# A change to a kernel

A Trainium2 kernel in Tile. Each change is traced through the code before it is run; then its result is given, and at the end why.

## The kernel

This version passes the check below. Parts that the changes do not touch are left out, as marked.

~~~python
import heapq
from contextlib import ExitStack
import numpy as np
import concourse.bass as bass
import concourse.tile as tile
from concourse import mybir
from concourse._compat import with_exitstack
F32 = mybir.dt.float32
FR = mybir.dt.float32r
BF = mybir.dt.bfloat16
F8 = mybir.dt.float8e4
AF = mybir.ActivationFunctionType
ALU = mybir.AluOpType
AX = mybir.AxisListType
PSUM = bass.MemoryType.PSUM
DRAM = bass.MemoryType.DRAM
MAGIC = 12582912.0
EPS = 1e-5
CFG = {
    "a": 17509.3,
    "a2": 9932.1,
    "a3": 18519.2,
# ... lines 23 to 56 left out
RINGS = {
    "xt": 2, "ct": 2, "cv": 2, "ln": 1, "R": 1, "RR": 1, "X": 1, "va": 3, "xd": 3, "qk": 4,
    "pS": 1, "pT": 1, "P": 5, "pa": 1, "U": 2, "N": 1, "xr": 1, "RB": 1, "x1": 4, "l2": 1,
    "xq": 1, "xqT": 2, "pf": 3, "z0": 2, "z1": 1, "hl": 2, "y": 1, "yq": 2, "ot": 1,
}
class Plan:
    LAT = {"pe": 0.2, "act": 0.2, "dve": 0.15, "pool": 0.15, "sp": 0.0}
    TABLE = 1.28
    DMA = (0.45, 0.65, 1.3)
    TURN = 0.1
    COLD = 0.1
    MODE = {"full": 0, "fast": 0, "half": 1, "cols": 2}
    def __init__(self, nc, rings, cfg):
        self.nc = nc
        self.free = dict.fromkeys(("pe", "act", "dve", "pool", "sp", "dma"), 0.0)
        self.port = {"dve": 0.0, "pool": 0.0}
        self.slots = {k: [0.0] * n for k, n in rings.items()}
        self.marks = {}
        self.tasks = []
        self.cfg = cfg
        self.now = 0.0
        self.done = 0.0
        self.eng = None
        self.table = None
        self.mode = 0
        self.locked = False
        self.tail = 0
    def put(self, ring, n=1):
        for _ in range(n):
            heapq.heappush(self.slots[ring], self.now)
    def mark(self, *key):
        self.marks[key] = self.now
    def add(self, name, gen):
        self.tasks.append([self.cfg[name], 0.0, None, gen, name, 0.0, None, 0.0])
    def step(self, t):
        self.now = max(t[1], t[7] + self.LAT[t[6]]) if t[6] else t[1]
# ... lines 93 to 123 left out
    def start(self, t, e):
        r = t[2]
        s = max(t[1], self.free[e])
        if t[6]:
            s = max(s, t[7] + (self.LAT[t[6]] if t[6] != e else 0.0))
        k = r[2] if len(r) > 2 else None
        if e == "pe":
            turn = self.MODE[k or "full"] != self.mode
            if turn:
                s = max(s, self.free[e] + self.TURN)
            if k in ("half", "fast") and (turn or s > self.free[e] + 0.1):
                s += self.COLD
        elif e == "pool":
            s = max(s, self.port["dve"])
        elif k == "port":
            s = max(s, self.port["pool"])
        return s
    def run(self):
        for t in list(self.tasks):
# ... lines 143 to 195 left out
):
    nc = tc.nc
    NB, C, T = x.shape
    NI = wgt.shape[1] // 128
    const = ctx.enter_context(tc.tile_pool(name="const", bufs=1))
    wts = ctx.enter_context(tc.tile_pool(name="wts", bufs=1))
    xp = ctx.enter_context(tc.tile_pool(name="xp", bufs=2))
    rp = ctx.enter_context(tc.tile_pool(name="rp", bufs=1))
    sp = ctx.enter_context(tc.tile_pool(name="sp", bufs=1))
    pp = ctx.enter_context(tc.tile_pool(name="pp", bufs=RINGS["P"]))
    op = ctx.enter_context(tc.tile_pool(name="op", bufs=1))
    sm = ctx.enter_context(tc.tile_pool(name="sm", bufs=2))
    fp = ctx.enter_context(tc.tile_pool(name="fp", bufs=1))
    ch = ctx.enter_context(tc.tile_pool(name="ch", bufs=2))
    x1p = ctx.enter_context(tc.tile_pool(name="x1p", bufs=RINGS["x1"]))
    dr = ctx.enter_context(tc.tile_pool(name="dr", bufs=3, space=DRAM))
    ps_s = ctx.enter_context(tc.tile_pool(name="ps_s", bufs=1, space=PSUM))
    ps_t = ctx.enter_context(tc.tile_pool(name="ps_t", bufs=1, space=PSUM))
    ps_a = ctx.enter_context(tc.tile_pool(name="ps_a", bufs=1, space=PSUM))
    ps_f = ctx.enter_context(tc.tile_pool(name="ps_f", bufs=3, space=PSUM))
    MHALF = const.tile([128, 1], F32, name="MHALF")
    nc.vector.memset(MHALF, -0.5)
    ones = const.tile([128, 128], F32, name="ones")
    nc.vector.memset(ones, 1.0)
    MAG = const.tile([128, 1], F32, name="MAG")
    nc.vector.memset(MAG, MAGIC)
    NMAG = const.tile([128, 1], F32, name="NMAG")
    nc.vector.memset(NMAG, -MAGIC)
    zeros = const.tile([128, 1], F32, name="zeros")
    nc.vector.memset(zeros, 0.0)
    vas = []
    for i in range(3):
        va = const.tile([128, 4, 8, 32], F32, name=f"va{i}")
        nc.gpsimd.memset(va[:, :, :, 16:32], 1.0)
        vas.append(va)
    qss = [sp.tile([128, 2, T], FR, name=f"qs{i}") for i in range(4)]
    kss = [sp.tile([128, 2, T], FR, name=f"ks{i}") for i in range(4)]
    CW = const.tile([128, 387], F32, name="CW")
    WQ, WK, WVT, BRP, MASK = CW[:, 0:128], CW[:, 128:256], CW[:, 256:384], CW[:, 384:386], CW[:, 386:387]
    CM = const.tile([128, 386], F32, name="CM")
    EYE, WOT, HADF, BVO = CM[:, 0:128], CM[:, 128:256], CM[:, 256:384], CM[:, 384:386]
    ROPE = const.tile([128, 2, T], F32, name="ROPE")
    COS, SIN = ROPE[:, 0, :], ROPE[:, 1, :]
    HAD = const.tile([128, 128], FR, name="HAD")
    BO = const.tile([128, 1], F32, name="BO")
    E = {"pe": nc.tensor, "act": nc.scalar, "dve": nc.vector, "pool": nc.gpsimd}
    WGQ = wts.tile([128, 4, NI * 128], F8, name="WGQ")
    WUQ = wts.tile([128, 4, NI * 128], F8, name="WUQ")
    WDQ = wts.tile([128, NI, 512], F8, name="WDQ")
    SW = const.tile([128, 3], F32, name="SW")
    p = Plan(nc, RINGS, CFG)
    p.tail = NB - 2
    st = [dict() for _ in range(NB)]
    NU = 2 * NB
    def s_const():
        for t, src, k in ((CW, cw, "cw"), (ROPE, rope, "rope"), (CM, cm, "cm")):
            yield "dma", 1.4 if k == "rope" else 0.6
            nc.sync.dma_start(out=t, in_=src)
            p.marks[(k,)] = p.done
        yield "on", "cm"
        yield "act", 0.2
# ... lines 257 to 260 left out
        pb = ps_f.tile([128, 512], F32, name="pf")
        nc.tensor.matmul(pb[:, 0:1], WOT, BVO[:, 0:1], start=True, stop=True)
        yield "dve", 0.1
        nc.vector.tensor_tensor(BO, pb[:, 0:1], BVO[:, 1:2], ALU.add)
        p.put("pf")
        p.mark("bo")
    def s_init():
        yield "on", "cw"
        z = zeros[:, :, None].to_broadcast([128, 2, T])
        for i in range(4):
            yield ("dve", "pool"), (1.13, 1.4), "port"
            E[p.eng].tensor_scalar(kss[i], z, MASK, None, ALU.add)
            p.mark("ks", i)
    SC = const.tile([128, 3], F32, name="SC")
    acc = const.tile([128, 12], F32, name="acc")
    srcs = [
        (wgt.rearrange("(k p) i -> k p i", p=128), WGQ),
        (wut.rearrange("(k p) i -> k p i", p=128), WUQ),
        (wdt.rearrange("(k j p) i -> k p j i", p=128, j=4), WDQ.rearrange("p (k j) i -> p k (j i)", k=4)),
    ]
    WT = {}
    WR = ("z0", "z1", "z0", "y")
    def s_w():
        for n in range(24):
            m, k = divmod(n % 12, 4)
            src = srcs[m][0][k]
            yield "get", WR[n % 4]
            yield "dma", 2.9
            w = fp.tile([128, 2048], F32, name=WR[n % 4], bufs=2 if WR[n % 4] == "z0" else 1)
            nc.sync.dma_start(out=w.rearrange("p (j i) -> p j i", j=4) if m == 2 else w, in_=src)
            WT[n] = w
            p.marks["w", n] = p.done
            p.now = p.done - 2.9
    def s_w1():
# ... lines 295 to 305 left out
        pw = ps_f.tile([128, 512], F32, name="pf")
# ... lines 307 to 315 left out
    def s_w2():
        yield "on", "sw"
        for n in range(12, 24):
            m, k = divmod(n % 12, 4)
            yield "on", "w", n
            yield ("pool", "dve"), (2.7, 1.25)
            w = WT[n]
            E[p.eng].tensor_scalar(w, w, SC[:, m : m + 1], MAGIC, ALU.mult, ALU.add)
            p.mark("w2", n)
    def s_w3():
        for n in range(12, 24):
            yield "on", "w2", n
            yield "dve", 1.2
            w = WT[n]
            nc.vector.tensor_scalar(w, w, MAGIC - 1.0, MAGIC + 1.0, ALU.max, ALU.min)
            p.mark("w3", n)
    def s_w4():
        for n in range(12, 24):
            m, k = divmod(n % 12, 4)
            yield "on", "w3", n
            yield "act", 1.95
            nc.scalar.activation(srcs[m][1][:, k, :], WT.pop(n), AF.Identity, bias=NMAG, saturate=False)
            p.put(WR[n % 4])
            if k == 3:
                p.mark("wr", m)
    def ln_stats(src, g):
        yield "dve", 0.6
        bs = sm.tile([128, 6], F32, name=g + "bs")
        nc.vector.bn_stats(bs, src)
        yield "dve", 0.08
        mv = sm.tile([128, 2], F32, name=g + "mv")
        nc.vector.bn_aggr(mv, bs)
        yield "dve", 0.14
        r = sm.tile([128, 1], F32, name=g + "rstd")
        nc.vector.tensor_scalar(r, mv[:, 1:2], EPS, None, ALU.add)
        yield "pool", 0.52
        r2 = sm.tile([128, 1], F32, name=g + "rstd2")
        nc.gpsimd.tensor_tensor(r2, r, MHALF, ALU.pow)
        yield "dve", 0.2
        nm = sm.tile([128, 1], F32, name=g + "nm")
        nc.vector.tensor_scalar(nm, mv[:, 0:1], r2, -1.0, ALU.mult, ALU.mult)
        return nm, r2
    def s_load():
        for b in range(NB):
# ... lines 360 to 365 left out
            s["x"] = xp.tile([128, T], F32, name="xt")
            nc.sync.dma_start(out=s["x"], in_=x[b])
            yield "dma", 0.73
            s["c"] = xp.tile([128, T], F32, name="ct")
            nc.sync.dma_start(out=s["c"], in_=cx[b])
            p.marks["ld", b] = p.done
    def proj(ps, r, ct, ln):
        for dh in range(2):
            w = bass.ds(64 * r + 32 * dh, 32)
            nc.tensor.matmul(ps[64 * dh + 32 : 64 * dh + 64, :], WK[:, w], ct, start=True, stop=True)
            nc.tensor.matmul(ps[64 * dh : 64 * dh + 32, :], WQ[:, w], ln, start=True, stop=True)
    def s_a():
        for b in range(NB):
# ... lines 379 to 384 left out
            yield "act", 0.59
            ln = xp.tile([128, T], F32, name="ln", bufs=1)
            nc.scalar.activation(ln, xt, AF.Identity, bias=nm, scale=r)
            p.put("xt")
            s["ln"] = ln
            p.mark("ln", b)
    def s_a2():
        for b in range(NB):
# ... lines 393 to 398 left out
            yield "get", "pf"
            yield "pe", 0.98, "cols"
            pr = ps_f.tile([128, 512], F32, name="pf")
            proj(pr, 0, ct, ln)
            yield "get", "R"
            yield "act", 0.585
            R = rp.tile([128, T], F32, name="R")
            nc.scalar.activation(R, pr, AF.Identity, bias=BRP[:, 0:1])
            p.put("pf")
            yield "get", "RR"
            yield "dma", 0.4, 0.56
            RR = rp.tile([128, T], F32, name="RR")
            nc.sync.dma_start(out=RR[0:64, :], in_=R[64:128, :])
            yield "dma", 0.4, 0.56
            nc.sync.dma_start(out=RR[64:128, :], in_=R[0:64, :])
            p.marks["rr", b] = p.done
            yield "get", "pf"
            yield "pe", 0.98, "cols"
            pq = ps_f.tile([128, 512], F32, name="pf")
            proj(pq, 1, ct, ln)
            p.put("ln")
            p.put("ct")
            yield "get", "X"
            yield "act", 0.585
            X = rp.tile([128, 4, T], FR, name="X")
            nc.scalar.activation(X[:, 1, :], pq, AF.Identity, bias=BRP[:, 1:2])
            yield "dve", 0.66
            nc.vector.scalar_tensor_tensor(
                X[:, 3, :], pq, BRP[:, 1:2], X[:, 1, :].bitcast(F32), ALU.add, ALU.subtract
            )
            p.put("pf")
# ... lines 430 to 432 left out
            xd = s["xd"] = dr.tile([8, 128, T], FR, name="xd")
# ... lines 434 to 439 left out
    def s_v():
        for b in range(NB):
# ... lines 442 to 446 left out
            yield "get", "pf"
            yield "pe", 0.94
            pv = ps_f.tile([128, 512], F32, name="pf")
            for kt in range(4):
                nc.tensor.matmul(
                    pv[:, bass.ts(kt, 128)], ct[:, bass.ts(kt, 128)], WVT, start=True, stop=True
                )
            p.put("cv")
            yield "get", "va"
            yield "act", 0.48
            nc.scalar.copy(
                vas[b % 3].rearrange("p k h d -> p (k h) d")[:, :, 0:16],
                pv.rearrange("p (kh d) -> p kh d", d=16),
            )
            p.put("pf")
            p.mark("va", b)
    def s_a3():
        for b in range(NB):
# ... lines 465 to 467 left out
            R, RR, X = s["R"]
# ... lines 469 to 515 left out
    SQ = {}
    def s_mpe():
        for u in range(NU):
# ... lines 519 to 521 left out
            for n in range(8):
# ... lines 523 to 526 left out
                ps = ps_s.tile([128, 2, 512], F32, name="pS")
# ... lines 528 to 532 left out
    def s_mdve():
        for u in range(NU):
            M = sm.tile([128, 16], F32, name="M")
# ... lines 536 to 545 left out
    def s_mfin():
        for u in range(NU):
# ... lines 548 to 552 left out
            M = SQ.pop(u)
# ... lines 554 to 556 left out
            pm = ps_f.tile([128, 512], F32, name="pf")
            nc.tensor.transpose(pm[0:16, 0:128], M, EYE)
            yield "act", 0.2
            mT = sm.tile([16, 2, 128], FR, name="mT")
# ... lines 561 to 565 left out
            md = dr.tile([2, 4, 512], FR, name="md")
# ... lines 567 to 574 left out
    TQ = {}
    def s_epe():
        for u in range(NU):
# ... lines 578 to 580 left out
            for n in range(8):
# ... lines 582 to 585 left out
                ps = ps_t.tile([128, 2, 512], F32, name="pT")
# ... lines 587 to 592 left out
    def s_eact():
        for u in range(NU):
            for n in range(8):
                yield "at", 0.5 * u + n / 16
                yield "get", "P"
                yield "on", "t", u, n
                yield "act", 0.86, "exp"
                P = pp.tile([128, 2, T], F32, name="P")
                nc.scalar.activation(P, TQ[u, n], AF.Exp, scale=0.25)
                TQ[u, n] = P
                p.put("pT")
                p.mark("p", u, n)
    def s_eav():
        for u in range(NU):
            b, hf = divmod(u, 2)
            va = vas[b % 3]
            yield "on", "va", b
            yield "get", "pa"
            for kt in range(4):
                yield "at", 0.5 * u + kt / 8
                yield "on", "p", u, 2 * kt + 1
                yield "pe", 0.98, "cols"
                if kt == 0:
                    av = ps_a.tile([128, 512], F32, name="pav")
                for t in range(2):
                    P = TQ.pop((u, 2 * kt + t))
                    for e in range(2):
                        h = 2 * t + e
                        nc.tensor.matmul(
                            av[32 * h : 32 * h + 32, :],
                            va[:, kt, 4 * hf + h, :],
                            P[:, e],
                            start=(kt == 0),
                            stop=(kt == 3),
                        )
                p.put("P", 2)
            if hf:
                p.put("va")
            TQ[u] = av
            p.mark("av", u)
    def s_u():
        for u in range(NU):
# ... lines 635 to 639 left out
            if hf == 0:
                st[b]["ud"] = dr.tile([2, 128, T], F32, name="ud")
            U = op.tile([128, T], F32, name="U", bufs=2)
# ... lines 643 to 649 left out
    def s_o():
        for b in range(NB):
# ... lines 652 to 657 left out
            sc = sm.tile([128, 32], F32, name="sc")
# ... lines 659 to 662 left out
            N = op.tile([128, T], F32, name="N")
# ... lines 664 to 666 left out
            xr = op.tile([128, T], F32, name="xr")
# ... lines 668 to 671 left out
            rc = sm.tile([128, 32], F32, name="rc")
            nc.vector.reciprocal(rc, sc)
            yield "dma", 0.1
            rd = dr.tile([8, T], F32, name="rd")
# ... lines 676 to 679 left out
            RB = op.tile([128, T], F32, name="RB")
# ... lines 681 to 692 left out
            po = ps_f.tile([128, 512], F32, name="pf")
# ... lines 694 to 696 left out
            x1 = x1p.tile([128, T], F32, name="x1")
# ... lines 698 to 702 left out
    def s_o2():
        for b in range(NB):
# ... lines 705 to 708 left out
            nm, r = yield from ln_stats(x1, "o")
            yield "get", "l2"
            yield "act", 0.59
            l2 = xp.tile([128, T], F32, name="l2", bufs=1)
            nc.scalar.activation(l2, x1, AF.Identity, bias=nm, scale=r)
            yield "dve", 0.6
            ax = sm.tile([128, 1], F32, name="ax")
            nc.vector.tensor_reduce(ax, l2, AX.X, ALU.max, apply_absolute_value=True)
            yield "dve", 0.08
            nc.vector.tensor_scalar(ax, ax, EPS, 1.0 / 128.0, ALU.max, ALU.mult)
            yield "dve", 0.08
            sx = sm.tile([128, 1], F32, name="sx")
            nc.vector.reciprocal(sx, ax)
            yield "get", "xq"
            yield "dve", 0.35, "port"
            nc.vector.tensor_scalar(l2, l2, sx, MAGIC, ALU.mult, ALU.add)
            yield "dve", 0.34, "port"
            xq = xp.tile([128, T], BF, name="xq", bufs=1)
            nc.vector.tensor_scalar(xq, l2, -MAGIC, 127.0, ALU.add, ALU.min)
            p.put("l2")
            yield "get", "xqT"
            yield "dma", 0.5, 1.23
            xqT = fp.tile([128, 4, 128], BF, name="xqT", bufs=2)
            s["xqT"] = xqT
            nc.sync.dma_start_transpose(out=xqT, in_=xq)
            p.now = p.done
            p.put("xq")
            if b == 0:
                yield "on", "sw"
            yield "dve", 0.2
            tk = sm.tile([128, 1], F32, name="tk", bufs=4)
            nc.vector.tensor_scalar(tk, ax, SW[:, 0:1], None, ALU.mult)
            cu = sm.tile([128, 1], F32, name="cu", bufs=4)
            s["tk"], s["cu"] = tk, cu
            nc.vector.tensor_scalar(cu, ax, SW[:, 1:2], (1.0 / np.sqrt(NI * 128)).item(), ALU.mult, ALU.mult)
            p.mark("o", b)
    def ffn_mm(ps, xqT, W, c):
        for k in range(4):
            nc.tensor.matmul(ps, xqT[:, k, :], W[:, k, bass.ts(c, 512)], start=(k == 0), stop=(k == 3))
    F = {}
    def s_gpe():
        for b in range(NB):
            s = st[b]
            yield "at", b
            yield "on", "o", b
            if b == 0:
                yield "on", "wr", 0
            yield "get", "z0"
            for c in range(4):
                yield "get", "pf"
                yield "pe", 0.864
                F["g", b, c] = ps_f.tile([128, 512], F32, name="pf")
                ffn_mm(F["g", b, c], s["xqT"], WGQ, c)
                p.mark("g", b, c)
            p.mark("gm", b)
    def s_gact():
        for b in range(NB):
            s = st[b]
            yield "at", b
            yield "on", "g", b, 1
            for c in range(4):
                yield "on", "g", b, c
                yield "act", 0.585, "silu", c < 3
                if c == 0:
                    s["z"] = fp.tile([128, 2048], F32, name="z0", bufs=2)
                nc.scalar.activation(s["z"][:, bass.ts(c, 512)], F.pop(("g", b, c)), AF.Silu, scale=s["tk"])
                p.put("pf")
                p.mark("gate", b, c)
    def s_upe():
        for b in range(NB):
            s = st[b]
            yield "at", b
            yield "on", "gm", b
            if b == 0:
                yield "on", "wr", 1
            for c in (0, 2, 1, 3):
                yield "get", "pf"
                yield "pe", 0.864
                F["u", b, c] = ps_f.tile([128, 512], F32, name="pf")
                ffn_mm(F["u", b, c], s["xqT"], WUQ, c)
                p.mark("u", b, c)
            p.put("xqT")
    def s_udve():
        for b in range(NB):
            yield "at", b
            for c in (0, 2, 1, 3):
                yield "on", "gate", b, c
                yield "on", "u", b, c
                yield "dve", 0.602
                zc = st[b]["z"][:, bass.ts(c, 512)]
                nc.vector.tensor_tensor(zc, zc, F.pop(("u", b, c)), ALU.mult)
                p.put("pf")
                p.mark("up", b, c)
    def s_bf(hf):
        for b in range(NB):
            yield "at", b
            yield "on", "up", b, 2
            if hf == 0:
                yield "get", "z1"
                st[b]["z1"] = fp.tile([128, 2048], F32, name="z1")
                p.mark("z1", b)
            else:
                yield "on", "z1", b
            src, dst = st[b]["z"], st[b]["z1"]
            yield "on", "up", b, hf
            yield "on", "up", b, hf + 2
            for i, w in enumerate((1024, 512, 256, 128)):
                n = 1024 // w
                a = src.rearrange("p (n x w) -> p n x w", x=2, w=w)
                d = dst.rearrange("p (n x w) -> p n x w", x=2, w=w)
                if n == 1:
                    u = (slice(None), 0, slice(None), slice(512 * hf, 512 * hf + 512))
                else:
                    u = (slice(None), slice(n // 2 * hf, n // 2 * hf + n // 2), slice(None), slice(None))
                av, dv = a[u], d[u]
                ix = lambda v, k: v[:, k] if n == 1 else v[:, :, k]
                for k, o in enumerate((ALU.add, ALU.subtract)):
                    yield ("pool", "dve"), (1.24, 0.602), "port"
                    E[p.eng].tensor_tensor(ix(dv, k), ix(av, 0), ix(av, 1), o)
                if i == 0:
                    p.mark("b0", b, hf)
                    yield "on", "b0", b, 1 - hf
                src, dst = dst, src
            p.mark("bf", b, hf)
            if hf:
                yield "on", "bf", b, 0
                p.put("z1")
    def s_zt():
        for b in range(NB):
            yield "at", b
            for c in range(4):
                yield "on", "bf", b, c // 2
                yield "get", "hl"
                yield "get", "pf"
                yield "pe", 0.44
                ps = ps_f.tile([128, 4, 128], F32, name="pf")
                for i in range(4):
                    nc.tensor.transpose(ps[:, i, :], st[b]["z"][:, bass.ts(4 * c + i, 128)], EYE)
                F["z", b, c] = ps
                p.mark("zt", b, c)
            p.put("z0")
    def s_hi():
        for b in range(NB):
            yield "at", b
            for c in range(4):
                yield "on", "zt", b, c
                yield "act", 0.48
                t = ch.tile([128, 4, 128], FR, name="hi")
                nc.scalar.copy(t, F["z", b, c])
                F["hi", b, c] = t
                p.mark("hi", b, c)
    def s_lo():
        for b in range(NB):
            yield "at", b
            for c in range(4):
                yield "on", "hi", b, c
                yield "dve", 0.602
                t = ch.tile([128, 4, 128], FR, name="lo")
                nc.vector.tensor_tensor(t, F.pop(("z", b, c)), F["hi", b, c].bitcast(F32), ALU.subtract)
                F["lo", b, c] = t
                p.put("pf")
                p.mark("lo", b, c)
    def s_hm():
        for b in range(NB):
            yield "at", b
            for c in range(4):
                yield "on", "lo", b, c
                if c == 0:
                    yield "get", "y"
                yield "get", "pf"
                yield "pe", 0.47, "fast"
                ps = ps_f.tile([128, 4, 128], F32, name="pf")
                h, t = F.pop(("hi", b, c)), F.pop(("lo", b, c))
                nc.tensor.matmul(ps, HAD, h, start=True, stop=False)
                nc.tensor.matmul(ps, HAD, t, start=False, stop=True)
                F["y", b, c] = ps
                p.put("hl")
                p.mark("hm", b, c)
    def s_yv():
        for b in range(NB):
            yield "at", b
            for c in range(4):
                yield "on", "hm", b, c
                yield "act", 0.48
                if c == 0:
                    st[b]["y"] = fp.tile([128, NI, 128], F32, name="y")
                y = st[b]["y"]
                nc.scalar.copy(y[:, 4 * c : 4 * c + 4], F.pop(("y", b, c)))
                p.put("pf")
                p.mark("yv", b, c)
    def s_am():
        for b in range(NB):
            s = st[b]
            yield "at", b
            for h in range(2):
                yield "on", "yv", b, 2 * h + 1
                yield "dve", 1.88
                if h == 0:
                    ya = sm.tile([128, 2, 128], F32, name="ya", bufs=1)
                nc.vector.tensor_reduce(
                    ya[:, h],
                    s["y"][:, 8 * h : 8 * h + 8].rearrange("p j t -> p t j"),
                    AX.X,
                    ALU.max,
                    apply_absolute_value=True,
                )
            yield "get", "pf"
            yield "pe", 0.12
            ps = ps_f.tile([128, 512], F32, name="pf")
            for h in range(2):
                nc.tensor.transpose(ps[:, bass.ts(h, 128)], ya[:, h], EYE)
            yield "dve", 0.33
            yc = sm.tile([128, 1], F32, name="yc", bufs=3)
            yr = sm.tile([128, 1], F32, name="yr", bufs=3)
            nc.vector.tensor_reduce(yc, ps[:, 0:256], AX.X, ALU.max)
            p.put("pf")
            yield "dve", 0.08
            nc.vector.tensor_scalar(yc, yc, s["cu"], EPS, ALU.mult, ALU.max)
            yield "dve", 0.08
            nc.vector.tensor_scalar(yc, yc, 1.0 / 128.0, None, ALU.mult)
            yield "dve", 0.08
            nc.vector.reciprocal(yr, yc)
            yield "dve", 0.08
            nc.vector.tensor_scalar(yr, yr, s["cu"], None, ALU.mult)
            yield "act", 0.27
            yb = sm.tile([128, 128], F32, name="yb", bufs=1)
            nc.scalar.activation(yb, ones, AF.Identity, scale=yr)
            yield "get", "pf"
            yield "pe", 0.06
            pb = ps_f.tile([128, 512], F32, name="pf")
            nc.tensor.transpose(pb[:, 0:128], yb, EYE)
            yield "act", 0.16
            YB = sm.tile([128, 1, 128], F32, name="YB", bufs=1)
            nc.scalar.copy(YB[:, 0], pb[:, 0:128])
            p.put("pf")
            s["yc"], s["YB"] = yc, YB
            p.mark("had", b)
            yield "dve", 0.08
            nc.vector.tensor_scalar(yc, yc, SW[:, 2:3], None, ALU.mult)
    def s_q():
        for b in range(NB):
            yield "at", b
            yield "on", "had", b
            for hf in range(2):
                yield ("pool", "dve"), (2.33, 1.14), "port"
                y = st[b]["y"][:, 8 * hf : 8 * hf + 8]
                E[p.eng].tensor_tensor(y, y, st[b]["YB"].to_broadcast([128, 8, 128]), ALU.mult)
                p.mark("q", b, hf)
    def s_q1():
        for b in range(NB):
            yield "at", b
            for hf in range(2):
                yield "on", "q", b, hf
                yield "act", 1.05
                y = st[b]["y"][:, 8 * hf : 8 * hf + 8]
                nc.scalar.activation(y, y, AF.Identity, bias=MAG)
                p.mark("q1", b, hf)
    def s_q2():
        for b in range(NB):
            s = st[b]
            yield "at", b
            yield "get", "yq"
            for hf in range(2):
                yield "on", "q1", b, hf
                yield "dve", 0.6, "port"
                if hf == 0:
                    s["yq"] = fp.tile([128, NI, 128], BF, name="yq", bufs=RINGS["yq"])
                w = slice(8 * hf, 8 * hf + 8)
                nc.vector.tensor_scalar(s["yq"][:, w], s["y"][:, w], -MAGIC, 127.0, ALU.add, ALU.min)
                p.mark("yq", b, hf)
            p.put("y")
    def s_dn():
        for b in range(NB):
            s = st[b]
            yield "at", b
            yield "on", "yq", b, 0
            if b == 0:
                yield "on", "wr", 2
            yield "get", "pf"
            ps = ps_f.tile([128, 512], F32, name="pf")
            for g in range(4):
                if g == 2:
                    yield "on", "yq", b, 1
                yield "pe", 0.864
                for j in range(4 * g, 4 * g + 4):
                    nc.tensor.matmul(ps, s["yq"][:, j, :], WDQ[:, j, :], start=(j == 0), stop=(j == NI - 1))
            p.put("yq")
            yield "get", "ot"
            yield "dve", 0.66
            ot = op.tile([128, T], F32, name="ot")
            nc.vector.scalar_tensor_tensor(ot, ps, s["yc"], s["x1"], ALU.mult, ALU.add)
            p.put("pf")
            p.put("x1")
            yield "dma", 0.73
            nc.sync.dma_start(out=out[b], in_=ot)
            p.now = p.done
            p.put("ot")
# ... lines 1006 to 1016 left out
_INS = ["x", "cx", "cw", "cm", "wgt", "wut", "wdt", "rope"]
def _layout(i):
    f = np.float32
    a = {k: np.asarray(v) for k, v in i.items()}
    T = a["x"].shape[2]
    def rows(w, d0):
        w = w.reshape(2, 4, 16, -1)[:, :, d0 : d0 + 8].reshape(2, 4, 2, 4, -1)
        return w.transpose(2, 0, 3, 1, 4).reshape(64, -1)
    r = {"x": a["x"], "cx": a["ctx_2048"]}
    wq, wk = (np.concatenate([rows(a["L0_xattn_W" + n], d) for d in (0, 8)]).T for n in "qk")
    bq, bk = a["L0_xattn_bq"], a["L0_xattn_bk"]
    b = [np.stack([rows(z, d).reshape(2, 32) for z in (bq, bk)], 1).reshape(128) for d in (0, 8)]
    mask = np.zeros((128, 1), f)
    mask[[48, 49, 112, 113]] = -1.0
    r["cw"] = np.concatenate([wq, wk, a["L0_xattn_Wv"].T, np.stack(b, 1), mask], 1)
    h = np.ones((1, 1), f)
    while h.shape[0] < 128:
        h = np.block([[h, h], [h, -h]])
    bvo = np.stack([a["L0_xattn_bv"], a["L0_xattn_bo"]], 1)
    r["cm"] = np.concatenate([np.eye(128, dtype=f), a["L0_xattn_Wo"].T, h, bvo], 1)
    r["wgt"] = a["L0_ffn_w_gate"].T
    r["wut"] = a["L0_ffn_w_up"].T
# ... lines 1039 to 1042 left out
    c8 = np.tile(np.repeat(co, 4, 0), (2, 1))
    s8 = np.tile(np.repeat(si, 4, 0), (2, 1))
    r["rope"] = np.stack([np.tile(c8, (4, 1)), np.concatenate([-s8, -s8, s8, s8], 0)], 1)
    return {k: np.ascontiguousarray(r[k], dtype=f) for k in _INS}
def kernel(**inputs):
    import concourse.bacc as _bacc
    import concourse.tile as _tile
    from concourse.bass_utils import run_bass_kernel_spmd as _run
    arrays = _layout(inputs)
    nc = _bacc.Bacc("TRN2", target_bir_lowering=False, num_devices=1)
    args = [nc.dram_tensor(k, v.shape, F32, kind="ExternalInput").ap() for k, v in arrays.items()]
    args.append(nc.dram_tensor("out", arrays["x"].shape, F32, kind="ExternalOutput").ap())
    with _tile.TileContext(nc) as tc:
        xattn_ffn(tc, *args)
    r = _run(nc, [arrays], core_ids=[0])
    return r.results[0]["out"]
~~~

## The check

Each version is built for the chip and then run in the instruction-level simulator with its race detector on. The run must end, and the outputs must be finite and agree with the reference within bounds. A version can fail by a data race, a semaphore race, a deadlock, NaN or inf, wrong values, a read of memory that it has not written, or a refusal by the build. The simulator fills memory that was never written with NaN and refuses most reads of bytes that still belong to an earlier tile. Tile gives a tile its slot at its first write; tiles of one tag take their slots in the order in which the code first writes them, while other ready work may be reordered; a deadlock over slots is found when the kernel is built.

## Change 1, to the kernel above

~~~diff
--- before.py
+++ after.py
@@ -57,12 +57,12 @@
 RINGS = {
     "xt": 2, "ct": 2, "cv": 2, "ln": 1, "R": 1, "RR": 1, "X": 1, "va": 3, "xd": 3, "qk": 4,
     "pS": 1, "pT": 1, "P": 5, "pa": 1, "U": 2, "N": 1, "xr": 1, "RB": 1, "x1": 4, "l2": 1,
-    "xq": 1, "xqT": 2, "pf": 3, "z0": 2, "z1": 1, "hl": 2, "y": 1, "yq": 2, "ot": 1,
+    "xq": 1, "xqT": 2, "pf": 1, "pg": 1, "z0": 2, "z1": 1, "hl": 1, "y": 1, "yq": 2, "ot": 1,
 }
 class Plan:
-    LAT = {"pe": 0.2, "act": 0.2, "dve": 0.15, "pool": 0.15, "sp": 0.0}
-    TABLE = 1.28
-    DMA = (0.45, 0.65, 1.3)
+    LAT = {"pe": 0.22, "act": 0.16, "dve": 0.15, "pool": 0.15, "sp": 0.0}
+    TABLE = 1.41
+    DMA = (0.45, 0.65, 2.0)
     TURN = 0.1
     COLD = 0.1
     MODE = {"full": 0, "fast": 0, "half": 1, "cols": 2}
@@ -129,10 +129,8 @@
         k = r[2] if len(r) > 2 else None
         if e == "pe":
             turn = self.MODE[k or "full"] != self.mode
-            if turn:
-                s = max(s, self.free[e] + self.TURN)
-            if k in ("half", "fast") and (turn or s > self.free[e] + 0.1):
-                s += self.COLD
+            cold = self.COLD if k in ("half", "fast") else 0.0
+            s = max(s + cold, self.free[e] + (self.TURN + cold if turn else 0.0))
         elif e == "pool":
             s = max(s, self.port["dve"])
         elif k == "port":
@@ -206,13 +204,14 @@
     op = ctx.enter_context(tc.tile_pool(name="op", bufs=1))
     sm = ctx.enter_context(tc.tile_pool(name="sm", bufs=2))
     fp = ctx.enter_context(tc.tile_pool(name="fp", bufs=1))
-    ch = ctx.enter_context(tc.tile_pool(name="ch", bufs=2))
+    ch = ctx.enter_context(tc.tile_pool(name="ch", bufs=RINGS["hl"]))
     x1p = ctx.enter_context(tc.tile_pool(name="x1p", bufs=RINGS["x1"]))
     dr = ctx.enter_context(tc.tile_pool(name="dr", bufs=3, space=DRAM))
     ps_s = ctx.enter_context(tc.tile_pool(name="ps_s", bufs=1, space=PSUM))
     ps_t = ctx.enter_context(tc.tile_pool(name="ps_t", bufs=1, space=PSUM))
     ps_a = ctx.enter_context(tc.tile_pool(name="ps_a", bufs=1, space=PSUM))
-    ps_f = ctx.enter_context(tc.tile_pool(name="ps_f", bufs=3, space=PSUM))
+    ps_g = ctx.enter_context(tc.tile_pool(name="ps_g", bufs=1, space=PSUM))
+    ps_f = ctx.enter_context(tc.tile_pool(name="ps_f", bufs=1, space=PSUM))
     MHALF = const.tile([128, 1], F32, name="MHALF")
     nc.vector.memset(MHALF, -0.5)
     ones = const.tile([128, 128], F32, name="ones")
@@ -221,6 +220,8 @@
     nc.vector.memset(MAG, MAGIC)
     NMAG = const.tile([128, 1], F32, name="NMAG")
     nc.vector.memset(NMAG, -MAGIC)
+    MAG7 = const.tile([128, 1], F32, name="MAG7")
+    nc.vector.memset(MAG7, MAGIC + 127.0)
     zeros = const.tile([128, 1], F32, name="zeros")
     nc.vector.memset(zeros, 0.0)
     vas = []
@@ -230,8 +231,9 @@
         vas.append(va)
     qss = [sp.tile([128, 2, T], FR, name=f"qs{i}") for i in range(4)]
     kss = [sp.tile([128, 2, T], FR, name=f"ks{i}") for i in range(4)]
-    CW = const.tile([128, 387], F32, name="CW")
+    CW = const.tile([128, 388], F32, name="CW")
     WQ, WK, WVT, BRP, MASK = CW[:, 0:128], CW[:, 128:256], CW[:, 256:384], CW[:, 384:386], CW[:, 386:387]
+    NEGC = CW[:, 387:388]
     CM = const.tile([128, 386], F32, name="CM")
     EYE, WOT, HADF, BVO = CM[:, 0:128], CM[:, 128:256], CM[:, 256:384], CM[:, 384:386]
     ROPE = const.tile([128, 2, T], F32, name="ROPE")
@@ -243,6 +245,10 @@
     WUQ = wts.tile([128, 4, NI * 128], F8, name="WUQ")
     WDQ = wts.tile([128, NI, 512], F8, name="WDQ")
     SW = const.tile([128, 3], F32, name="SW")
+    ob = const.tile([128, 1], BF, name="ob")
+    nc.vector.memset(ob, 1.0)
+    NEG = const.tile([2, 128], BF, name="NEG")
+    CS = const.tile([2, 512], BF, name="CS")
     p = Plan(nc, RINGS, CFG)
     p.tail = NB - 2
     st = [dict() for _ in range(NB)]
@@ -266,6 +272,8 @@
         p.mark("bo")
     def s_init():
         yield "on", "cw"
+        yield "dve", 0.2
+        nc.vector.tensor_scalar(NEG, ones[0:2, :], NEGC[0:2], None, ALU.mult)
         z = zeros[:, :, None].to_broadcast([128, 2, T])
         for i in range(4):
             yield ("dve", "pool"), (1.13, 1.4), "port"
@@ -336,8 +344,27 @@
             yield "act", 1.95
             nc.scalar.activation(srcs[m][1][:, k, :], WT.pop(n), AF.Identity, bias=NMAG, saturate=False)
             p.put(WR[n % 4])
-            if k == 3:
+            if k == 3 and m < 2:
                 p.mark("wr", m)
+        yield "get", "pf"
+        yield "pe", 3.5
+        pc = ps_f.tile([128, 512], F32, name="pf")
+        for j in range(NI):
+            nc.tensor.matmul(pc[0:1, :], ob, WDQ[:, j, :], start=(j == 0), stop=(j == NI - 1))
+        yield "dve", 0.6
+        ca = const.tile([1, 512], F32, name="ca")
+        nc.vector.tensor_scalar(ca, pc[0:1, :], 1.0 / 64.0, MAGIC, ALU.mult, ALU.add)
+        yield "dve", 0.6, "port"
+        cb = const.tile([1, 2, 512], BF, name="cb")
+        nc.vector.tensor_scalar(cb[:, 0], ca, -MAGIC, None, ALU.add)
+        yield "dve", 0.6, "port"
+        nc.vector.tensor_scalar(ca, ca, -MAGIC, -64.0, ALU.add, ALU.mult)
+        yield "dve", 0.6
+        nc.vector.tensor_tensor(cb[:, 1], pc[0:1, :], ca, ALU.add)
+        p.put("pf")
+        yield "dma", 0.1
+        nc.sync.dma_start(out=CS, in_=cb)
+        p.marks["wr", 2] = p.done
     def ln_stats(src, g):
         yield "dve", 0.6
         bs = sm.tile([128, 6], F32, name=g + "bs")
@@ -382,7 +409,7 @@
             xt = s["x"]
             nm, r = yield from ln_stats(xt, "a")
             yield "get", "ln"
-            yield "act", 0.59
+            yield "act", 0.78
             ln = xp.tile([128, T], F32, name="ln", bufs=1)
             nc.scalar.activation(ln, xt, AF.Identity, bias=nm, scale=r)
             p.put("xt")
@@ -396,11 +423,11 @@
             ct, ln = s["c"], s["ln"]
             if b == 0:
                 yield "on", "cw"
+            yield "get", "R"
             yield "get", "pf"
             yield "pe", 0.98, "cols"
             pr = ps_f.tile([128, 512], F32, name="pf")
             proj(pr, 0, ct, ln)
-            yield "get", "R"
             yield "act", 0.585
             R = rp.tile([128, T], F32, name="R")
             nc.scalar.activation(R, pr, AF.Identity, bias=BRP[:, 0:1])
@@ -412,13 +439,13 @@
             yield "dma", 0.4, 0.56
             nc.sync.dma_start(out=RR[64:128, :], in_=R[0:64, :])
             p.marks["rr", b] = p.done
+            yield "get", "X"
             yield "get", "pf"
             yield "pe", 0.98, "cols"
             pq = ps_f.tile([128, 512], F32, name="pf")
             proj(pq, 1, ct, ln)
             p.put("ln")
             p.put("ct")
-            yield "get", "X"
             yield "act", 0.585
             X = rp.tile([128, 4, T], FR, name="X")
             nc.scalar.activation(X[:, 1, :], pq, AF.Identity, bias=BRP[:, 1:2])
@@ -444,6 +471,7 @@
             ct = st[b]["c"]
             if b == 0:
                 yield "on", "cw"
+            yield "get", "va"
             yield "get", "pf"
             yield "pe", 0.94
             pv = ps_f.tile([128, 512], F32, name="pf")
@@ -452,7 +480,6 @@
                     pv[:, bass.ts(kt, 128)], ct[:, bass.ts(kt, 128)], WVT, start=True, stop=True
                 )
             p.put("cv")
-            yield "get", "va"
             yield "act", 0.48
             nc.scalar.copy(
                 vas[b % 3].rearrange("p k h d -> p (k h) d")[:, :, 0:16],
@@ -596,7 +623,7 @@
                 yield "at", 0.5 * u + n / 16
                 yield "get", "P"
                 yield "on", "t", u, n
-                yield "act", 0.86, "exp"
+                yield "act", 0.92, "exp"
                 P = pp.tile([128, 2, T], F32, name="P")
                 nc.scalar.activation(P, TQ[u, n], AF.Exp, scale=0.25)
                 TQ[u, n] = P
@@ -708,7 +735,7 @@
             x1 = s["x1"]
             nm, r = yield from ln_stats(x1, "o")
             yield "get", "l2"
-            yield "act", 0.59
+            yield "act", 0.75
             l2 = xp.tile([128, T], F32, name="l2", bufs=1)
             nc.scalar.activation(l2, x1, AF.Identity, bias=nm, scale=r)
             yield "dve", 0.6
@@ -720,11 +747,14 @@
             sx = sm.tile([128, 1], F32, name="sx")
             nc.vector.reciprocal(sx, ax)
             yield "get", "xq"
-            yield "dve", 0.35, "port"
-            nc.vector.tensor_scalar(l2, l2, sx, MAGIC, ALU.mult, ALU.add)
-            yield "dve", 0.34, "port"
+            yield "get", "pf"
+            yield "act", 0.75
+            w = ps_f.tile([128, 512], F32, name="pf")
+            nc.scalar.activation(w, l2, AF.Identity, bias=MAG, scale=sx)
+            yield "dve", 0.6
             xq = xp.tile([128, T], BF, name="xq", bufs=1)
-            nc.vector.tensor_scalar(xq, l2, -MAGIC, 127.0, ALU.add, ALU.min)
+            nc.vector.tensor_scalar(xq, w, -MAGIC, 127.0, ALU.add, ALU.min)
+            p.put("pf")
             p.put("l2")
             yield "get", "xqT"
             yield "dma", 0.5, 1.23
@@ -735,17 +765,30 @@
             p.put("xq")
             if b == 0:
                 yield "on", "sw"
-            yield "dve", 0.2
+            yield "dve", 0.14
             tk = sm.tile([128, 1], F32, name="tk", bufs=4)
             nc.vector.tensor_scalar(tk, ax, SW[:, 0:1], None, ALU.mult)
+            yield "dve", 0.14
             cu = sm.tile([128, 1], F32, name="cu", bufs=4)
             s["tk"], s["cu"] = tk, cu
             nc.vector.tensor_scalar(cu, ax, SW[:, 1:2], (1.0 / np.sqrt(NI * 128)).item(), ALU.mult, ALU.mult)
             p.mark("o", b)
-    def ffn_mm(ps, xqT, W, c):
-        for k in range(4):
-            nc.tensor.matmul(ps, xqT[:, k, :], W[:, k, bass.ts(c, 512)], start=(k == 0), stop=(k == 3))
+    HALF = (slice(0, 64), slice(64, 128))
+    def ffn_mm(ps, xqT, W, hf):
+        for r in range(2):
+            for k in range(4):
+                for j in range(2):
+                    h = HALF[j ^ r]
+                    nc.tensor.matmul(
+                        ps[:, j],
+                        xqT[h, k, :],
+                        W[h, k, bass.ts(hf + 2 * j, 512)],
+                        start=(r == 0 and k == 0),
+                        stop=(r == 1 and k == 3),
+                    )
     F = {}
+    def zpair(z, hf):
+        return z.rearrange("p (j h c) -> p h j c", j=2, h=2)[:, hf]
     def s_gpe():
         for b in range(NB):
             s = st[b]
@@ -754,26 +797,25 @@
             if b == 0:
                 yield "on", "wr", 0
             yield "get", "z0"
-            for c in range(4):
-                yield "get", "pf"
-                yield "pe", 0.864
-                F["g", b, c] = ps_f.tile([128, 512], F32, name="pf")
-                ffn_mm(F["g", b, c], s["xqT"], WGQ, c)
-                p.mark("g", b, c)
+            for hf in range(2):
+                yield "get", "pg"
+                yield "pe", 1.73, "half"
+                F["g", b, hf] = ps_g.tile([128, 2, 512], F32, name="pg")
+                ffn_mm(F["g", b, hf], s["xqT"], WGQ, hf)
+                p.mark("g", b, hf)
             p.mark("gm", b)
     def s_gact():
         for b in range(NB):
             s = st[b]
             yield "at", b
-            yield "on", "g", b, 1
-            for c in range(4):
-                yield "on", "g", b, c
-                yield "act", 0.585, "silu", c < 3
-                if c == 0:
+            for hf in range(2):
+                yield "on", "g", b, hf
+                yield "act", 0.96, "silu", hf == 0
+                if hf == 0:
                     s["z"] = fp.tile([128, 2048], F32, name="z0", bufs=2)
-                nc.scalar.activation(s["z"][:, bass.ts(c, 512)], F.pop(("g", b, c)), AF.Silu, scale=s["tk"])
-                p.put("pf")
-                p.mark("gate", b, c)
+                nc.scalar.activation(zpair(s["z"], hf), F.pop(("g", b, hf)), AF.Silu, scale=s["tk"])
+                p.put("pg")
+                p.mark("gate", b, hf)
     def s_upe():
         for b in range(NB):
             s = st[b]
@@ -781,28 +823,28 @@
             yield "on", "gm", b
             if b == 0:
                 yield "on", "wr", 1
-            for c in (0, 2, 1, 3):
-                yield "get", "pf"
-                yield "pe", 0.864
-                F["u", b, c] = ps_f.tile([128, 512], F32, name="pf")
-                ffn_mm(F["u", b, c], s["xqT"], WUQ, c)
-                p.mark("u", b, c)
+            for hf in range(2):
+                yield "get", "pg"
+                yield "pe", 1.73, "half"
+                F["u", b, hf] = ps_g.tile([128, 2, 512], F32, name="pg")
+                ffn_mm(F["u", b, hf], s["xqT"], WUQ, hf)
+                p.mark("u", b, hf)
             p.put("xqT")
     def s_udve():
         for b in range(NB):
             yield "at", b
-            for c in (0, 2, 1, 3):
-                yield "on", "gate", b, c
-                yield "on", "u", b, c
-                yield "dve", 0.602
-                zc = st[b]["z"][:, bass.ts(c, 512)]
-                nc.vector.tensor_tensor(zc, zc, F.pop(("u", b, c)), ALU.mult)
-                p.put("pf")
-                p.mark("up", b, c)
+            for hf in range(2):
+                yield "on", "gate", b, hf
+                yield "on", "u", b, hf
+                yield "dve", 1.13
+                zc = zpair(st[b]["z"], hf)
+                nc.vector.tensor_tensor(zc, zc, F.pop(("u", b, hf)), ALU.mult)
+                p.put("pg")
+                p.mark("up", b, hf)
     def s_bf(hf):
         for b in range(NB):
             yield "at", b
-            yield "on", "up", b, 2
+            yield "on", "up", b, 0
             if hf == 0:
                 yield "get", "z1"
                 st[b]["z1"] = fp.tile([128, 2048], F32, name="z1")
@@ -811,7 +853,6 @@
                 yield "on", "z1", b
             src, dst = st[b]["z"], st[b]["z1"]
             yield "on", "up", b, hf
-            yield "on", "up", b, hf + 2
             for i, w in enumerate((1024, 512, 256, 128)):
                 n = 1024 // w
                 a = src.rearrange("p (n x w) -> p n x w", x=2, w=w)
@@ -836,72 +877,82 @@
     def s_zt():
         for b in range(NB):
             yield "at", b
-            for c in range(4):
-                yield "on", "bf", b, c // 2
+            for c in range(2):
+                yield "on", "bf", b, c
                 yield "get", "hl"
-                yield "get", "pf"
-                yield "pe", 0.44
-                ps = ps_f.tile([128, 4, 128], F32, name="pf")
-                for i in range(4):
-                    nc.tensor.transpose(ps[:, i, :], st[b]["z"][:, bass.ts(4 * c + i, 128)], EYE)
+                yield "get", "pg"
+                yield "pe", 0.88, "half"
+                ps = ps_g.tile([128, 8, 128], F32, name="pg")
+                for r in range(2):
+                    for i in range(4):
+                        for j in range(2):
+                            h = HALF[j ^ r]
+                            k = 4 * j + i
+                            nc.tensor.transpose(ps[:, k, h], st[b]["z"][h, bass.ts(8 * c + k, 128)], EYE[h, h])
                 F["z", b, c] = ps
                 p.mark("zt", b, c)
             p.put("z0")
     def s_hi():
         for b in range(NB):
             yield "at", b
-            for c in range(4):
+            for c in range(2):
                 yield "on", "zt", b, c
-                yield "act", 0.48
-                t = ch.tile([128, 4, 128], FR, name="hi")
+                yield "act", 0.86
+                t = ch.tile([128, 8, 128], FR, name="hi")
                 nc.scalar.copy(t, F["z", b, c])
                 F["hi", b, c] = t
                 p.mark("hi", b, c)
     def s_lo():
         for b in range(NB):
             yield "at", b
-            for c in range(4):
+            for c in range(2):
                 yield "on", "hi", b, c
-                yield "dve", 0.602
-                t = ch.tile([128, 4, 128], FR, name="lo")
+                yield "dve", 1.13
+                t = ch.tile([128, 8, 128], FR, name="lo")
                 nc.vector.tensor_tensor(t, F.pop(("z", b, c)), F["hi", b, c].bitcast(F32), ALU.subtract)
                 F["lo", b, c] = t
-                p.put("pf")
+                p.put("pg")
                 p.mark("lo", b, c)
     def s_hm():
         for b in range(NB):
             yield "at", b
-            for c in range(4):
+            for c in range(2):
                 yield "on", "lo", b, c
                 if c == 0:
                     yield "get", "y"
-                yield "get", "pf"
-                yield "pe", 0.47, "fast"
-                ps = ps_f.tile([128, 4, 128], F32, name="pf")
-                h, t = F.pop(("hi", b, c)), F.pop(("lo", b, c))
-                nc.tensor.matmul(ps, HAD, h, start=True, stop=False)
-                nc.tensor.matmul(ps, HAD, t, start=False, stop=True)
+                yield "get", "pg"
+                yield "pe", 0.94, "half"
+                ps = ps_g.tile([128, 8, 128], F32, name="pg")
+                v = F.pop(("hi", b, c)), F.pop(("lo", b, c))
+                for r in range(2):
+                    for k in range(2):
+                        for j in range(2):
+                            h = HALF[j ^ r]
+                            w = slice(4 * j, 4 * j + 4)
+                            nc.tensor.matmul(
+                                ps[:, w], HAD[h, :], v[k][h, w], start=(r == 0 and k == 0), stop=(r == 1 and k == 1)
+                            )
                 F["y", b, c] = ps
                 p.put("hl")
                 p.mark("hm", b, c)
     def s_yv():
         for b in range(NB):
             yield "at", b
-            for c in range(4):
+            for c in range(2):
                 yield "on", "hm", b, c
-                yield "act", 0.48
+                yield "act", 0.86
                 if c == 0:
                     st[b]["y"] = fp.tile([128, NI, 128], F32, name="y")
                 y = st[b]["y"]
-                nc.scalar.copy(y[:, 4 * c : 4 * c + 4], F.pop(("y", b, c)))
-                p.put("pf")
+                nc.scalar.copy(y[:, 8 * c : 8 * c + 8], F.pop(("y", b, c)))
+                p.put("pg")
                 p.mark("yv", b, c)
     def s_am():
         for b in range(NB):
             s = st[b]
             yield "at", b
             for h in range(2):
-                yield "on", "yv", b, 2 * h + 1
+                yield "on", "yv", b, h
                 yield "dve", 1.88
                 if h == 0:
                     ya = sm.tile([128, 2, 128], F32, name="ya", bufs=1)
@@ -944,7 +995,7 @@
             s["yc"], s["YB"] = yc, YB
             p.mark("had", b)
             yield "dve", 0.08
-            nc.vector.tensor_scalar(yc, yc, SW[:, 2:3], None, ALU.mult)
+            nc.vector.tensor_scalar(yc, yc, SW[:, 2:3], -1.0, ALU.mult, ALU.mult)
     def s_q():
         for b in range(NB):
             yield "at", b
@@ -970,11 +1021,11 @@
             yield "get", "yq"
             for hf in range(2):
                 yield "on", "q1", b, hf
-                yield "dve", 0.6, "port"
+                yield "act", 1.05
                 if hf == 0:
                     s["yq"] = fp.tile([128, NI, 128], BF, name="yq", bufs=RINGS["yq"])
                 w = slice(8 * hf, 8 * hf + 8)
-                nc.vector.tensor_scalar(s["yq"][:, w], s["y"][:, w], -MAGIC, 127.0, ALU.add, ALU.min)
+                nc.scalar.activation(s["yq"][:, w], s["y"][:, w], AF.Relu, bias=MAG7, scale=-1.0)
                 p.mark("yq", b, hf)
             p.put("y")
     def s_dn():
@@ -986,12 +1037,13 @@
                 yield "on", "wr", 2
             yield "get", "pf"
             ps = ps_f.tile([128, 512], F32, name="pf")
-            for g in range(4):
-                if g == 2:
+            for g in range(2):
+                if g:
                     yield "on", "yq", b, 1
-                yield "pe", 0.864
-                for j in range(4 * g, 4 * g + 4):
-                    nc.tensor.matmul(ps, s["yq"][:, j, :], WDQ[:, j, :], start=(j == 0), stop=(j == NI - 1))
+                yield "pe", 1.73 + 0.22 * g
+                for j in range(8 * g, 8 * g + 8):
+                    nc.tensor.matmul(ps, s["yq"][:, j, :], WDQ[:, j, :], start=(j == 0), stop=False)
+            nc.tensor.matmul(ps, NEG, CS, start=False, stop=True)
             p.put("yq")
             yield "get", "ot"
             yield "dve", 0.66
@@ -1026,8 +1078,9 @@
     wq, wk = (np.concatenate([rows(a["L0_xattn_W" + n], d) for d in (0, 8)]).T for n in "qk")
     bq, bk = a["L0_xattn_bq"], a["L0_xattn_bk"]
     b = [np.stack([rows(z, d).reshape(2, 32) for z in (bq, bk)], 1).reshape(128) for d in (0, 8)]
-    mask = np.zeros((128, 1), f)
-    mask[[48, 49, 112, 113]] = -1.0
+    mask = np.zeros((128, 2), f)
+    mask[[48, 49, 112, 113], 0] = -1.0
+    mask[0:2, 1] = -127.0 * 64.0, -127.0
     r["cw"] = np.concatenate([wq, wk, a["L0_xattn_Wv"].T, np.stack(b, 1), mask], 1)
     h = np.ones((1, 1), f)
     while h.shape[0] < 128:
~~~

### Trace

1. The diff, hunk by hunk.
- `RINGS`, `LAT`, `TABLE`, `DMA`, `start`: `pf` 3→1, new `pg` 1, `hl` 2→1; planner costs.
- Pools: `ch` bufs 1; `ps_f` bufs 1; new `ps_g`, tag `pg`.
- Constants: `MAG7`, `CW` 388 columns, `NEGC`, `ob`, `NEG` [2,128] bf16, `CS` [2,512] bf16.
- `s_init` writes `NEG`. `s_w4` forms column sums of `WDQ` in `pc`, splits them into `cb`, DMAs them to `CS`, moves mark `wr 2`.
- `s_a`, `s_a2`, `s_v`, `s_eact`: costs; `R`, `X`, `va` are taken before `pf`.
- `s_o2`: rounding goes through a PSUM tile `w`.
- `ffn_mm`, `zpair`, gate, up, `s_bf`: two-bank tiles, 64-row halves.
- `s_zt`, `s_hi`, `s_lo`, `s_hm`, `s_yv`, `s_am`: 8-block chunks, half-row transposes and matmuls, `yc` negated.
- `s_q2`: Relu on ScalarE. `s_dn`: extra `NEG`×`CS` matmul. `_layout`: second mask column.

2. Do the banks fit? `pS` [128,2,512] fp32 takes 2, `pT` 2, `pav` 1, `pg` 2 ([8,128] fp32 is also 4096 bytes), `pf` 1: total 8 of 8. Before: 2+2+1+3 = 8. In SBUF `hi` and `lo` go from 2×2048 to 1×4096 bytes each, unchanged. Added per partition: `ca` 2048, `cb` 2048, `CS` 1024, `NEG` 256, small columns, about 5.4 KB. The total is not formed here.

3. Can one `pf` slot or one `pg` slot deadlock? `s_a2` and `s_v` now take the destination ring first. `s_o2` holds `xq` before `pf`. `s_zt` takes `hl`, then `pg`; `s_lo` puts `pg`; `s_hm` gets `pg` and puts `hl`, so chunk 1 of `s_zt` waits at `hl` holding no `pg`. `s_upe` waits for `gm`, after both gate tiles are issued; `s_gact` frees them needing only `z0`, taken in `s_gpe`. An up tile's reader needs `gate b,hf`, already independent of `pg`. `s_dn` takes `pf` at `yq b,0`; `yq b,1` needs only `s_q`, `s_q1`, `s_q2`, none using `pf`; it then waits for `ot`, released by the previous `s_dn` trip. `s_am`, `s_mfin`, `s_o`, `s_w1` and `run` are partly left out; the printed lines close no cycle.

4. `ffn_mm` by hand, `hf`=0. r=0: (k0,j0) rows 0–63→bank A `start`; (k0,j1) rows 64–127→bank B `start`; then A, B alternately to k3. r=1: (k0,j0) rows 64–127→A, (k0,j1) rows 0–63→B, up to k3 with `stop`. Each bank gets one start and all 8 (k, half) pieces. Bank j holds chunk `hf + 2*j`; `zpair` addresses column j·1024 + hf·512 + c, which is chunk 2j+hf. Stage 0 of `s_bf` reads `512*hf` in x=0,1, chunks hf and hf+2, so `up b,hf` covers the removed wait on `hf + 2`. The arithmetic holds.

5. Are the writes of different row tiles into one bank ordered? Matmul 7 (r=0,k3,j0) writes bank A from rows 0–63; matmul 8 writes B from rows 64–127; matmul 9 (r=1,k0,j0) writes A from rows 64–127; matmul 10 writes B from rows 0–63. All outputs span 128 partitions, so every quadrant is shared. The Trainium skill, PSUM — Partial Sum Buffer, says different row tiles may not access one bank at the same time, that software must synchronise them, and that such writes raise the collision error at 4 or more columns. Both writers are TensorE instructions on one tile `ps`, which Tile gives queue order only; the loop has no wait between r=0 and r=1.

6. Does array occupancy close it? Matmul 9 uses the rows of matmul 8, which might delay it past 7. The Trainium skill, TensorE: Matmul & The Clock Gate, says matmuls start and end in program order, while those on distinct row groups run concurrently, a few ns apart. End order does not say that 7 has ended when 9 starts, nor 8 when 10 starts; a streaming matmul's drain overlaps the next fill. No line makes completion of 7 precede the start of 9. The pair is unordered on every call, first at b=0, hf=0 of the gate.

7. The same pattern elsewhere. `s_zt`: `ps[:, k, h]` with k=4j+i puts j=0 in bank A, j=1 in bank B; r=0 writes A columns 0–63 of each block from rows 0–63, r=1 writes A columns 64–127 from rows 64–127. Coverage is full and nothing accumulates, but bank A changes row tile unguarded. `s_hm`: `ps[:, w]` is one bank per j, start at (r0,k0), four pieces each, again a swap at r=1. In `s_dn` the `NEG`, `CS` matmul has K=2, rows 0–1, and writes the bank directly after a 128-row matmul; the two share rows 0–1, a lesser concern.

8. The new quantisation. After `s_q1`, y = MAGIC+q. Relu(−y + MAGIC+127) = max(127−q, 0) = 127 − min(q,127), range 0 to 255, exact in bf16; 12583039 is exact in fp32. The sum over `yq`·W is 127·S − Σq'W, S the column sum. `ca` = MAGIC + round(S/64) = MAGIC + a; `cb[:,0]` = a, |a| ≤ 2048/64 = 32; `cb[:,1]` = S − 64a, |·| ≤ 32. `NEG` rows are −8128 and −127, seven significant bits, exact. The added term is −127·(64a + S − 64a) = −127·S, leaving −Σq'W; `yc` carries −1.0. The result matches.

9. Writers and legality of new names. `NEG` is written after `on cw`, from `ones[0:2]` and `NEGC[0:2]`, same partitions; `cw` has 128·3+2+2 = 388 columns. `pc` reads all 16 `WDQ` blocks after n=23 in the same generator. `cb[:,0]` reads `ca` before its rewrite, tracked by Tile. `CS` lands before `wr 2`, which `s_dn` awaits. The DMA pairs [2,512] with [1,2,512], 1024 bf16 elements each side, no cast. `w` is an fp32 ScalarE write to PSUM, legal by the 4-byte rule, read once by VectorE with one PSUM input. `tensor_tensor(cb[:, 1], pc, ca)` also has one PSUM input. The `s_am` wait `yv b,h` matches blocks 8h to 8h+7.

10. Weighing. Space in PSUM, values and printed slot orders close. The fault that stands is step 5: two row tiles write one bank of one tile with queue order only, on every schedule, in three functions. A build refusal on SBUF growth or the reshaped DMA would come earlier but is not shown by any printed line. The forecast is a PSUM bank conflict at the r=0→r=1 swap in the first `ffn_mm`; the residual chance of a pass lies in matmul 8's occupancy of rows 64–127 counting as order.

Verdict before the run: it fails with a data race (chance of passing: 35 in 100).

### Result

The version failed with a data race.

~~~text
PsumBankConflict: PSUM bank conflict (core 0): PE WRITE(pg_1394) and the earlier PE WRITE(pg_1394) both use PSUM bank 5, partitions 0-31, and nothing orders them: the earlier instruction is PE instruction #448 and engine PE is only synchronized with PE instructions through #425. PSUM collision: two Tensor Engine matmuls from different row tiles (stationary operands at SBUF partitions 0 and 64, tiling mode 64x128) write the same PSUM bank quadrant (partitions 0-127 and 0-127) without ordering. The PE array runs different row tiles of one tiling mode concurrently; on trn2 this is NRT error 1004 (PSUM_COLLISION) at 4 or more fp32 columns per matmul and silently wrong sums at 1-2 columns.
Prior Instruction I-1401 :  PE Matmult out=[dt.float32@pg_1394_set:[[1024, 128], [1, 512]]] in=[dt.float8e4@WGQ_136_set+6144:[[8192, 64], [1, 512]], dt.bfloat16@xqT_1309_set+384:[[512, 64], [1, 128]]] start_tensor_calc=False stop_tensor_calc=False tile_size=(64, 128) tile_position=(0, 0) ldweights=False 
Current Instruction I-1403 :  PE Matmult out=[dt.float32@pg_1394_set:[[1024, 128], [1, 512]]] in=[dt.float8e4@WGQ_136_set+524288:[[8192, 64], [1, 512]], dt.bfloat16@xqT_1309_set+32768:[[512, 64], [1, 128]]] start_tensor_calc=False stop_tensor_calc=False tile_size=(64, 128) tile_position=(64, 0) ldweights=False 
~~~

## Trying a fix

Step 5 found it: matmul 7 is I-1401, rows from partition 0; matmul 9 is I-1403, rows from 64; both write bank 5. A repair can give each bank one row tile: full-row sums in `ffn_mm` and `s_hm`, one bank per half in `s_zt`.

~~~diff
--- before.py
+++ after.py
@@ -776,15 +776,13 @@
     HALF = (slice(0, 64), slice(64, 128))
     def ffn_mm(ps, xqT, W, hf):
-        for r in range(2):
-            for k in range(4):
-                for j in range(2):
-                    h = HALF[j ^ r]
-                    nc.tensor.matmul(
-                        ps[:, j],
-                        xqT[h, k, :],
-                        W[h, k, bass.ts(hf + 2 * j, 512)],
-                        start=(r == 0 and k == 0),
-                        stop=(r == 1 and k == 3),
-                    )
+        for k in range(4):
+            for j in range(2):
+                nc.tensor.matmul(
+                    ps[:, j],
+                    xqT[:, k, :],
+                    W[:, k, bass.ts(hf + 2 * j, 512)],
+                    start=(k == 0),
+                    stop=(k == 3),
+                )
     F = {}
     def zpair(z, hf):
@@ -800,5 +798,5 @@
             for hf in range(2):
                 yield "get", "pg"
-                yield "pe", 1.73, "half"
+                yield "pe", 1.73
                 F["g", b, hf] = ps_g.tile([128, 2, 512], F32, name="pg")
                 ffn_mm(F["g", b, hf], s["xqT"], WGQ, hf)
@@ -826,5 +824,5 @@
             for hf in range(2):
                 yield "get", "pg"
-                yield "pe", 1.73, "half"
+                yield "pe", 1.73
                 F["u", b, hf] = ps_g.tile([128, 2, 512], F32, name="pg")
                 ffn_mm(F["u", b, hf], s["xqT"], WUQ, hf)
@@ -883,12 +881,10 @@
                 yield "get", "pg"
                 yield "pe", 0.88, "half"
-                ps = ps_g.tile([128, 8, 128], F32, name="pg")
-                for r in range(2):
-                    for i in range(4):
-                        for j in range(2):
-                            h = HALF[j ^ r]
-                            k = 4 * j + i
-                            nc.tensor.transpose(ps[:, k, h], st[b]["z"][h, bass.ts(8 * c + k, 128)], EYE[h, h])
-                F["z", b, c] = ps
+                ps = ps_g.tile([128, 2, 8, 64], F32, name="pg")
+                for k in range(8):
+                    for j in range(2):
+                        h = HALF[j]
+                        nc.tensor.transpose(ps[:, j, k, :], st[b]["z"][h, bass.ts(8 * c + k, 128)], EYE[h, h])
+                F["z", b, c] = ps.rearrange("p h k c -> p k h c")
                 p.mark("zt", b, c)
             p.put("z0")
@@ -900,5 +896,5 @@
                 yield "act", 0.86
                 t = ch.tile([128, 8, 128], FR, name="hi")
-                nc.scalar.copy(t, F["z", b, c])
+                nc.scalar.copy(t.rearrange("p k (h c) -> p k h c", h=2), F["z", b, c])
                 F["hi", b, c] = t
                 p.mark("hi", b, c)
@@ -910,5 +906,10 @@
                 yield "dve", 1.13
                 t = ch.tile([128, 8, 128], FR, name="lo")
-                nc.vector.tensor_tensor(t, F.pop(("z", b, c)), F["hi", b, c].bitcast(F32), ALU.subtract)
+                nc.vector.tensor_tensor(
+                    t.rearrange("p k (h c) -> p k h c", h=2),
+                    F.pop(("z", b, c)),
+                    F["hi", b, c].rearrange("p k (h c) -> p k h c", h=2).bitcast(F32),
+                    ALU.subtract,
+                )
                 F["lo", b, c] = t
                 p.put("pg")
@@ -922,15 +923,11 @@
                     yield "get", "y"
                 yield "get", "pg"
-                yield "pe", 0.94, "half"
+                yield "pe", 0.94, "fast"
                 ps = ps_g.tile([128, 8, 128], F32, name="pg")
                 v = F.pop(("hi", b, c)), F.pop(("lo", b, c))
-                for r in range(2):
-                    for k in range(2):
-                        for j in range(2):
-                            h = HALF[j ^ r]
-                            w = slice(4 * j, 4 * j + 4)
-                            nc.tensor.matmul(
-                                ps[:, w], HAD[h, :], v[k][h, w], start=(r == 0 and k == 0), stop=(r == 1 and k == 1)
-                            )
+                for k in range(2):
+                    for j in range(2):
+                        w = slice(4 * j, 4 * j + 4)
+                        nc.tensor.matmul(ps[:, w], HAD, v[k][:, w], start=(k == 0), stop=(k == 1))
                 F["y", b, c] = ps
                 p.put("hl")
~~~

The sums now use all 128 rows, so no bank changes row tile. The transposes keep their halves, but rows 0-63 fill one bank and rows 64-127 the other: 8·64 fp32 is exactly 2 KiB, and the `pg` total stays at two banks. The new risk lies in the four-dimensional views of `s_hi` and `s_lo`. The `NEG` matmul of two rows in `s_dn` might show a second fault. Neither outweighs the closed swap. Chance of passing: 82 in 100.

The patched version passed the check.

The run confirms the repair in the simulator; the patched version was not run on a chip. The patch cures the fault: `ffn_mm` and `s_hm` sum over full rows, and `s_zt` keeps its halves with one bank each. It gives up the row-half overlap that the change brought to `ffn_mm` and `s_hm`. One row tile per bank is not the only repair that the rule allows: a wait for the first row tile's instructions before the second row tile's in the same bank would meet it too. The views in `s_hi` and `s_lo` and the `NEG` matmul passed along with it; no run tested a hunk alone.

## Why change 1 failed

The rule comes from the Trainium skill, PSUM — Partial Sum Buffer: different row tiles may not access one bank at the same time, and software must synchronise them. Before the change each matmul of `ffn_mm` and `s_hm` and each transpose of `s_zt` took all 128 rows, so none of them had a second row tile.

A chip would be exposed too: that page reports error 1004 from 4 fp32 columns up, and these write 512; the actual overlap on a chip is not run.

The trace in hindsight. Step 5 decided it, and step 6 rightly refused the matmul between the two as an ordering. One slip stands in step 3: it calls `s_am` partly left out, but `s_am` is printed whole; the forecast does not rest on it.

The result settles step 10's doubts: the build accepted the SBUF growth and the `CS` DMA, and occupancy of rows 64–127 does not count as order in the check. The message gives neither the batch nor the function by name. The swaps of step 7 in `s_zt` and `s_hm` were not reached by the failing run, and the patched version has neither. The `NEG`, `CS` matmul stands unchanged in the patched version and passed the check, so step 7's lesser concern brought no failure. Step 2 formed no SBUF total, and step 3's deadlock check could not see the left-out lines of `run`, `s_o`, `s_mfin` and `s_w1`; the patched version passed with those lines as they were.

To carry over. When a change splits matmuls or transposes into row tiles (operands that start at different partitions, such as 0 and 64), list bank and row tile for each instruction in issue order, and check that no bank is written from a second row tile without a wait on the first; alternating banks in queue order is not such a wait.
